# A change to a kernel

A Trainium2 kernel in raw Bass for eight cores. Each change is traced through the code before it is run; then its result is given, and at the end why.

## The inputs

From the reference program:

~~~python
kernel_name = 'mk_recurrent_d1_jaxref_1024_8ab2b6'
def setup_inputs(seed: int = 0):
    np.random.seed(seed)
    _w = jnp.asarray
    def _L0_attn_setup():
        import jax, jax.numpy as jnp
        import numpy as np
        D_MODEL = 1024
        NUM_HEADS = 16
        D_K = D_MODEL // NUM_HEADS
        ROPE_THETA = 10000.0
        def _apply_rope(t):
            S, dk = (t.shape[-2], t.shape[-1])
            inv_freq = 1.0 / ROPE_THETA ** (jnp.arange(0, dk, 2) / dk)
            angles = jnp.outer(jnp.arange(S), inv_freq)
            cos = jnp.repeat(jnp.cos(angles), 2, axis=-1).astype(t.dtype)
            sin = jnp.repeat(jnp.sin(angles), 2, axis=-1).astype(t.dtype)
            t_even = t[..., 0::2]
            t_odd = t[..., 1::2]
            t_rot = jnp.stack([-t_odd, t_even], axis=-1).reshape(t.shape)
            return t * cos + t_rot * sin
        key = jax.random.key(seed)
        kx, kq, kk, kv, ko = jax.random.split(key, 5)
        B, S = (4, 2048)
        std = (2.0 / (D_MODEL + D_MODEL)) ** 0.5
        def w(k):
            return jax.random.truncated_normal(k, -3.0, 3.0, (D_MODEL, D_MODEL), jnp.float32) * std
        return {'x': jax.random.normal(kx, (B, S, D_MODEL), jnp.float32), 'Wq': w(kq), 'Wk': w(kk), 'Wv': w(kv), 'Wo': w(ko)}
    _L0_attn_in = _L0_attn_setup()
    def _L0_ffn_setup():
        import jax, jax.numpy as jnp
        import numpy as np
        B, S, H, F, G = (8, 2048, 1024, 4096, 128)
        EPS = 1e-05
        def _dequant(q, scales, g):
            K, N = q.shape
            w = (q.astype(jnp.float32) - 128.0).reshape(K // g, g, N) * scales[:, None, :]
            return w.reshape(K, N)
        key = jax.random.key(seed)
        ks = jax.random.split(key, 8)
        x = jax.random.normal(ks[0], (B, S, H), dtype=jnp.float32)
        ln_gamma = jnp.ones((H,), jnp.float32)
        ln_beta = jnp.zeros((H,), jnp.float32)
        fc1_q = jax.random.randint(ks[1], (H, F), 0, 256, dtype=jnp.int32)
        fc2_q = jax.random.randint(ks[2], (F, H), 0, 256, dtype=jnp.int32)
        fc1_scales = jax.random.uniform(ks[3], (H // G, F), jnp.float32) * 0.02 + 0.001
        fc2_scales = jax.random.uniform(ks[4], (F // G, H), jnp.float32) * 0.02 + 0.001
        fc1_bias = jax.random.normal(ks[5], (F,), jnp.float32) * 0.02
        fc2_bias = jax.random.normal(ks[6], (H,), jnp.float32) * 0.02
        return {'x': x, 'ln_gamma': ln_gamma, 'ln_beta': ln_beta, 'fc1_q': fc1_q, 'fc1_scales': fc1_scales, 'fc1_bias': fc1_bias, 'fc2_q': fc2_q, 'fc2_scales': fc2_scales, 'fc2_bias': fc2_bias}
    _L0_ffn_in = _L0_ffn_setup()
    _d = {
        "L0_attn_x": _L0_attn_in["x"],
        "L0_attn_Wq": _L0_attn_in["Wq"],
        "L0_attn_Wk": _L0_attn_in["Wk"],
        "L0_attn_Wv": _L0_attn_in["Wv"],
        "L0_attn_Wo": _L0_attn_in["Wo"],
        "L0_ffn_ln_gamma": _L0_ffn_in["ln_gamma"],
        "L0_ffn_ln_beta": _L0_ffn_in["ln_beta"],
        "L0_ffn_fc1_q": _L0_ffn_in["fc1_q"],
        "L0_ffn_fc1_scales": _L0_ffn_in["fc1_scales"],
        "L0_ffn_fc1_bias": _L0_ffn_in["fc1_bias"],
        "L0_ffn_fc2_q": _L0_ffn_in["fc2_q"],
        "L0_ffn_fc2_scales": _L0_ffn_in["fc2_scales"],
        "L0_ffn_fc2_bias": _L0_ffn_in["fc2_bias"],
    }
    _x0 = _d["L0_attn_x"]
    _d["L0_attn_x"] = jax.random.normal(jax.random.fold_in(jax.random.key(seed), 1), (8, 2048, 1024), dtype=_x0.dtype)
    del _x0
    return _d
~~~

## The kernel

This version passes the check below. Parts that the changes do not touch are left out, as marked.

~~~python
import numpy as np
import ml_dtypes
from contextlib import ExitStack
import concourse.bass as bass
import concourse.mybir as mybir
from concourse.bass_utils import run_bass_kernel_spmd
F32 = mybir.dt.float32
BF16 = mybir.dt.bfloat16
I32 = mybir.dt.int32
AF = mybir.ActivationFunctionType
ALU = mybir.AluOpType
AX = mybir.AxisListType
S = 2048
D = 1024
H = 16
DK = 64
F = 4096
NT = S // 128
NCH = D // 128
NFC = F // 128
NP = H // 2
EPS = 1e-5
LN8 = float(np.log(0.125))
BASE = 16896
TOP = 229344
class Eng:
    def __init__(self, sem):
        self.sem = sem
        self.n = 0
        self.items = []
        self.seen = {}
    def do(self, fn):
        self.items.append(fn)
    def tick(self, fn):
        self.n += 1
        self.items.append(lambda e: fn(e).then_inc(self.sem, 1))
        return (self.sem, self.n)
    def wait(self, *toks):
        for tok in toks:
            if tok is None:
                continue
            sem, v = tok
            if self.seen.get(sem.num, 0) >= v:
                continue
            self.seen[sem.num] = v
            self.items.append(lambda e, sem=sem, v=v: e.wait_ge(sem, v))
    def dma(self, slot, out, in_):
        slot.n += 16
        self.items.append(lambda e: e.dma_start(out=out, in_=in_).then_inc(slot.sem, 16))
        return (slot.sem, slot.n)
class Slot:
    def __init__(self, sem):
        self.sem = sem
        self.n = 0
def fap(t, dims, offset=0):
    return bass.AP(t, offset, [[t.shape[1], 128]] + [list(d) for d in dims])
def build_nc():
    nc = bass.Bass("TRN2", target_bir_lowering=False)
    nc.sbuf_base = TOP
    x_d = nc.dram_tensor("x", [S, D], F32, kind="ExternalInput")
    wq_d = nc.dram_tensor("wq", [NP * 128, D], F32, kind="ExternalInput")
    wk_d = nc.dram_tensor("wk", [NP * 128, D], F32, kind="ExternalInput")
    wv_d = nc.dram_tensor("wv", [D, D], F32, kind="ExternalInput")
    wo_d = nc.dram_tensor("wo", [D, D], F32, kind="ExternalInput")
    gam_d = nc.dram_tensor("ln_gamma", [128, NCH], F32, kind="ExternalInput")
    bet_d = nc.dram_tensor("ln_beta", [128, NCH], F32, kind="ExternalInput")
    q1_d = nc.dram_tensor("fc1_q", [NFC * 128, D], I32, kind="ExternalInput")
    s1_d = nc.dram_tensor("fc1_scales", [NFC, D], F32, kind="ExternalInput")
    b1_d = nc.dram_tensor("fc1_bias", [128, NFC], F32, kind="ExternalInput")
    q2_d = nc.dram_tensor("fc2_q", [F, D], I32, kind="ExternalInput")
    s2_d = nc.dram_tensor("fc2_scales", [NFC, D], F32, kind="ExternalInput")
    b2_d = nc.dram_tensor("fc2_bias", [D], F32, kind="ExternalInput")
    ths_d = nc.dram_tensor("ths", [128, S], F32, kind="ExternalInput")
    thc_d = nc.dram_tensor("thc", [128, S], F32, kind="ExternalInput")
    idn_d = nc.dram_tensor("ident", [128, 128], F32, kind="ExternalInput")
    msk_d = nc.dram_tensor("cmask", [128, 128], F32, kind="ExternalInput")
    out_d = nc.dram_tensor("out", [S, D], F32, kind="ExternalOutput")
    y_d = nc.dram_tensor("y_spill", [8 * 128, NFC * 256], BF16, kind="Internal")
    w1_d = nc.dram_tensor("w1_deq", [NFC * 128, D], BF16, kind="Internal")
    w2_d = nc.dram_tensor("w2_deq", [F, D], BF16, kind="Internal")
    g2_d = nc.dram_tensor("g2_row", [16, 128], F32, kind="Internal")
    def at(name, cols, dt, off):
        return nc.alloc_sbuf_tensor_at(name, [128, cols], dt, offset=off).ap().tensor
    pos = [BASE]
    def const(name, cols, dt, size):
        off = pos[0]
        pos[0] += (cols * size + 31) // 32 * 32
        return at(name, cols, dt, off)
# ... lines 89 to 93 left out
    idn_f = const("idn_f", 128, F32, 4)
    msk = const("msk", 128, BF16, 2)
    ones64 = const("ones64", 64, BF16, 2)
    hsel = const("hsel", 32, BF16, 2)
    ones_row = const("ones_row", 128, BF16, 2)
# ... lines 99 to 106 left out
    ln8 = const("ln8", 1, F32, 4)
    nm = const("nm", 2, F32, 4)
    nm2 = const("nm2", 4, F32, 4)
    stb = const("stb", 2, BF16, 2)
    negub = const("negub", NP, F32, 4)
    def region(size):
        off = pos[0]
        pos[0] += size
        assert pos[0] <= TOP, pos[0]
        return off
    RA, RB, RC = region(32768), region(32768), region(32768)
    RD = region(16384)
    RE = region(20480)
    RF = region(12288)
    RG = region(18432)
    RH = region(8192)
    RI = region(8192)
    RK = region(20480)
    xn = at("xn", NCH * S, BF16, RA)
    v_tm = at("v_tm", NT * D, BF16, RB)
    o_fm = at("o_fm", NP * S, BF16, RC)
    qb = [[at(f"qk{i}{j}", S, BF16, RD + 8192 * i + 4096 * j) for j in range(2)] for i in range(2)]
    raw = [at(f"raw{j}", S, BF16, RE + 4096 * j) for j in range(2)]
    swp = [at(f"swp{j}", S, BF16, RE + 8192 + 4096 * j) for j in range(2)]
    sq = at("sq", S, BF16, RE + 16384)
# ... lines 132 to 134 left out
    cos_t = at("cos_t", S, BF16, RI)
    sin_t = at("sin_t", S, BF16, RI + 4096)
# ... lines 137 to 143 left out
    xnb = [at(f"xnb{i}", D, BF16, RK + 16384 + 2048 * i) for i in range(2)]
    wv = [at(f"wv{p}", NCH * 256, BF16, RC + 4096 * (4 + p)) for p in range(4)]
    ths = at("ths_sb", S, F32, RG)
    thc = at("thc_sb", S, F32, RG + 8192)
    g2_rep = at("g2_rep", S, BF16, RI)
    w2a = at("w2a", 16 * D, BF16, RB)
    w2b = at("w2b", 16 * D, BF16, RD)
    w1t = [at(f"w1t{i}", D, BF16, RH + 2048 * i) for i in range(4)]
# ... lines 152 to 157 left out
    with ExitStack() as es:
        def sem(name):
            return es.enter_context(nc.semaphore(name))
        PE, VE, SC, GP, SP = (Eng(sem(n)) for n in ("cPE", "cVE", "cSC", "cGP", "cSP"))
        def slot(name):
            return Slot(sem(name))
        ps = [es.enter_context(nc.psum_tensor(f"ps{i}", [128, 1024], F32)) for i in range(4)]
        fb = [ps[3][:, 0:512], ps[3][:, 512:1024]]
        sl_c, sl_cp, sl_cm = slot("sC"), slot("sCP"), slot("sCM")
        sl_x = [slot(f"sX{i}") for i in range(8)]
        sl_s0 = [slot(f"sS0{i}") for i in range(4)]
        sl_th = slot("sTH")
        sl_wv = [slot(f"sWV{i}") for i in range(4)]
        sl_w = [slot(f"sW{i}") for i in range(2)]
        sl_sw = [slot(f"sSW{i}") for i in range(2)]
        sl_dl = [slot(f"sDL{i}") for i in range(3)]
# ... lines 174 to 184 left out
        heavy = [False]
        def later(n, fn):
            put_off.append((now[0] + n, fn))
        def step():
            now[0] += 1
            heavy[0] = False
            due = [p for p in put_off if p[0] <= now[0]]
            for p in due:
                put_off.remove(p)
            for p in due:
                p[1]()
# ... lines 196 to 203 left out
        t_eps = GP.tick(lambda e: e.memset(eps[:], EPS))
        GP.wait(t_eps)
        GP.do(lambda e: e.memset(hsel[0:64, 0:1], 1.0))
        t_gp0 = GP.tick(lambda e: e.memset(hsel[64:128, 1:2], 1.0))
        def load_wqk(m, wait=None):
            GP.wait(wait)
            GP.dma(sl_w[m % 2], wqk[m % 2][0][:], wq_d[128 * m:128 * (m + 1), :])
            return GP.dma(sl_w[m % 2], wqk[m % 2][1][:], wk_d[128 * m:128 * (m + 1), :])
# ... lines 212 to 214 left out
        def load_x(t):
            if t >= 8:
                SP.wait(t_xn[t - 8])
            t_x[t] = SP.dma(sl_x[t % 8], xbuf[t % 8][:], x_d[128 * t:128 * (t + 1), :])
# ... lines 219 to 231 left out
        def norm(t):
            xb, xo = xbuf[t % 8], xnb[t % 2]
            VE.wait(t_r1[t])
            tok = VE.tick(lambda e: e.tensor_scalar(
                nb[:, t:t + 1], mv[:, 2 * t:2 * t + 1], r1[:, t:t + 1], -1.0, ALU.mult, ALU.mult))
            SC.wait(tok, t_T.get(t - 2))
            t_xn[t] = SC.tick(lambda e: e.activation(
                xo[:], xb[:], AF.Identity, bias=nb[:, t:t + 1], scale=r1[:, t:t + 1]))
        def transp(t):
            xo = xnb[t % 2]
            pt = fb[t % 2].bitcast(BF16)
            PE.wait(t_xn[t], t_idn, t_ev.get(t - 2))
            for fc in range(NCH):
                fn = (lambda fc: lambda e: e.transpose(
                    pt[:, 128 * fc:128 * (fc + 1)], xo[:, 128 * fc:128 * (fc + 1)], idn[:]))(fc)
                if fc < NCH - 1:
                    PE.do(fn)
                else:
                    t_T[t] = PE.tick(fn)
        def to_xn(t):
            pt = fb[t % 2].bitcast(BF16)
            SC.wait(t_T[t])
            t_ev[t] = SC.tick(lambda e: e.activation(
                fap(xn, [[S, NCH], [1, 128]], offset=128 * t),
                pt.rearrange("p (a b) -> p a b", b=128), AF.Copy))
        f_free = {0: None, 1: None}
        f_next = [0]
        t_raw, t_sq, t_nq, t_swap, t_rope = {}, {}, {}, {}, {}
        t_sqf = [None]
        t_last_s = {}
        t_unit = {}
        t_wv, t_v, t_vmm = {}, {}, {}
        t_nm, t_neg, t_row, t_stb, t_trn = {}, {}, {}, {}, {}
        def take_bank():
            b = f_next[0] % 2
            f_next[0] += 1
            PE.wait(f_free[b])
            return b
        def side_bank():
            b = f_next[0] % 2
            PE.wait(f_free[b])
            return b
        def unit(m, j, tg, bank=None, free=None):
            state = {}
            def one(fc):
                if fc == 0:
                    if bank is None:
                        state["b"] = take_bank()
                        state["p"] = fb[state["b"]]
                    else:
                        PE.wait(free)
                        state["p"] = bank
                    PE.wait(t_wqk[m], t_ev[4 * tg + 3])
                p = state["p"]
                w = wqk[m % 2][j]
                fn = (lambda e: e.matmul(p, w[:, 128 * fc:128 * (fc + 1)],
                                         xn[:, S * fc + 512 * tg:S * fc + 512 * (tg + 1)],
                                         start=(fc == 0), stop=(fc == NCH - 1)))
                if fc < NCH - 1:
                    PE.do(fn)
                    return
                tok = PE.tick(fn)
                t_unit[(m, j, tg)] = tok
                VE.wait(tok, t_rope.get((m - 1, j)))
                t_raw[(m, j, tg)] = VE.tick(lambda e: e.tensor_copy(raw[j][:, 512 * tg:512 * (tg + 1)], p))
                if bank is None:
                    f_free[state["b"]] = t_raw[(m, j, tg)]
                if tg == 3:
                    swap(m, j)
                    square(m, j)
                    later(3 if m == 1 else 5, lambda: rope(m, j))
                    if j == 1 and m + 2 < NP:
                        t_wqk[m + 2] = load_wqk(m + 2, tok)
            return [(1.0, (lambda fc: lambda: one(fc))(fc)) for fc in range(NCH)]
        def load_wv(p):
            t_wv[p] = GP.dma(sl_wv[p], fap(wv[p], [[256, NCH], [1, 256]]),
                             bass.AP(wv_d, 256 * p, [[D, 128], [128 * D, NCH], [1, 256]]))
        def v_unit(p, t2, bank=None, free=None, put=None):
            state = {}
            def one(u, fc):
                t = 2 * t2 + u
                if (u, fc) == (0, 0):
                    if bank is None:
                        state["b"] = take_bank()
                        state["p"] = fb[state["b"]]
                    else:
                        PE.wait(free)
                        state["p"] = bank
                    PE.wait(t_wv[p], t_ev[2 * t2 + 1])
                z = state["p"]
                fn = (lambda e: e.matmul(
                    z[:, 256 * u:256 * (u + 1)], xn[:, S * fc + 128 * t:S * fc + 128 * (t + 1)],
                    wv[p][:, 256 * fc:256 * (fc + 1)], start=(fc == 0), stop=(fc == NCH - 1)))
                if (u, fc) != (1, NCH - 1):
                    PE.do(fn)
                    return
                tok = PE.tick(fn)
                t_vmm[p] = tok
                def out():
                    VE.wait(tok)
                    t_v[(p, t2)] = VE.tick(lambda e: e.tensor_copy(
                        fap(v_tm, [[D, 2], [1, 256]], offset=2 * D * t2 + 256 * p),
                        z.rearrange("p (a b) -> p a b", b=256)))
                    if bank is None:
                        f_free[state["b"]] = t_v[(p, t2)]
                if put is None:
                    out()
                else:
                    put(out)
            return [(0.5, (lambda u, fc: lambda: one(u, fc))(u, fc)) for u in range(2) for fc in range(NCH)]
        def swap(m, j):
            SP.wait(t_raw[(m, j, 3)], t_rope.get((m - 1, j)))
            for a, b in ((0, 32), (32, 0), (64, 96), (96, 64)):
                t_swap[(m, j)] = SP.dma(sl_sw[j], swp[j][a:a + 32, :], raw[j][b:b + 32, :])
        def square(m, j):
            VE.wait(t_raw[(m, j, 3)], t_sqf[0])
            t_sq[(m, j)] = VE.tick(lambda e: e.tensor_mul(sq[:], raw[j][:], raw[j][:]))
        def norm_mm(m, j):
            b = side_bank()
            src = sqb if (m, j) == (0, 1) else sq
            PE.wait(t_sq[(m, j)], t_gp0)
            for tg in range(4):
                fn = (lambda tg: lambda e: e.matmul(
                    ps[3][32 * tg:32 * (tg + 1), 512 * b:512 * (b + 1)], hsel[:],
                    src[:, 512 * tg:512 * (tg + 1)], start=True, stop=True,
                    tile_position=(0, 32 * tg), skip_group_check=True))(tg)
                if tg < 3:
                    PE.do(fn)
                else:
                    tok = PE.tick(fn)
            if src is sq:
                t_sqf[0] = tok
            VE.wait(tok)
            if j == 0:
                VE.wait(t_trn.get(m - 1))
            t_nm[(m, j)] = VE.tick(lambda e: e.reduce_max(nm[:, j:j + 1], fb[b], axis=AX.X))
            f_free[b] = t_nm[(m, j)]
        def bound_rows(m):
            b = side_bank()
            PE.wait(t_nm[(m, 0)], t_nm[(m, 1)], t_c)
            PE.do(lambda e: e.transpose(ps[3][0:1, 512 * b:512 * b + 128], nm[:, 0:1], idn_f[:]))
            tok = PE.tick(lambda e: e.transpose(ps[3][0:1, 512 * b + 128:512 * b + 256], nm[:, 1:2], idn_f[:]))
            t_trn[m] = tok
            VE.wait(tok)
            tok = VE.tick(lambda e: e.reduce_max(
                nm2[0:1, 0:2], ps[3][0:1, 512 * b:512 * b + 256].rearrange("p (a b) -> p a b", b=128), axis=AX.X))
            f_free[b] = tok
            VE.wait(tok)
            tok = VE.tick(lambda e: e.tensor_scalar(
                nm2[0:1, 2:3], nm2[0:1, 0:1], nm2[0:1, 1:2], 1e-18, ALU.mult, ALU.max))
            SC.wait(tok, t_gp0)
            tok = SC.tick(lambda e: e.activation(nm2[0:1, 3:4], nm2[0:1, 2:3], AF.Ln))
            SC.wait(tok)
            tok = SC.tick(lambda e: e.activation(nm2[0:1, 2:3], nm2[0:1, 3:4], AF.Exp, scale=0.5,
                                                 bias=ln8[0:1, 0:1]))
            VE.wait(tok)
            t_stb[m] = VE.tick(lambda e: e.tensor_scalar(
                stb[0:1, 0:1], nm2[0:1, 2:3], 1.0, -1.0, ALU.add, ALU.mult))
        def bound_bc(m):
            b = side_bank()
            PE.wait(t_stb[m])
            tok = PE.tick(lambda e: e.matmul(fb[b][:, 0:1], ones_row[0:1, :], stb[0:1, 0:1], start=True, stop=True))
            VE.wait(tok)
            t_neg[m] = VE.tick(lambda e: e.tensor_copy(negub[:, m:m + 1], fb[b][:, 0:1]))
            f_free[b] = t_neg[m]
        def rope(m, j):
            def by_sin():
                heavy[0] = True
                VE.wait(t_swap[(m, j)], t_cos)
                VE.do(lambda e: e.tensor_mul(swp[j][:], swp[j][:], sin_t[:]))
            def by_cos():
                heavy[0] = True
                tok = VE.tick(lambda e: e.tensor_mul(raw[j][:], raw[j][:], cos_t[:]))
                later(max(1, 1 + 20 * (m - 1) - now[0]), lambda: add(tok))
            def add(tok):
                heavy[0] = True
                VE.wait(tok, t_last_s.get(m - 2))
                t_rope[(m, j)] = VE.tick(lambda e: e.tensor_add(qb[m % 2][j][:], raw[j][:], swp[j][:]))
            by_sin()
            later(1, by_cos)
        load_wv(0)
        for t in range(1, 8):
            load_x(t)
        load_c = [(idn_f, idn_d[:]), (gam, gam_d[:]), (bet, bet_d[:]), (b1, b1_d[:]),
# ... lines 416 to 419 left out
        def qk0(j, tg):
            p = ps[2][:, 512 * j:512 * (j + 1)]
            PE.wait(t_wqk[0], t_ev[4 * tg + 3], t_raw.get((0, j, tg - 1)))
            for fc in range(NCH):
                fn = (lambda fc: lambda e: e.matmul(
                    p, wqk[0][j][:, 128 * fc:128 * (fc + 1)], xn[:, S * fc + 512 * tg:S * fc + 512 * (tg + 1)],
                    start=(fc == 0), stop=(fc == NCH - 1)))(fc)
                if fc < NCH - 1:
                    PE.do(fn)
                else:
                    tok = PE.tick(fn)
            t_unit[(0, j, tg)] = tok
        def raw0(j, tg):
            VE.wait(t_unit[(0, j, tg)])
            t_raw[(0, j, tg)] = VE.tick(lambda e: e.tensor_copy(
                raw[j][:, 512 * tg:512 * (tg + 1)], ps[2][:, 512 * j:512 * (j + 1)]))
            SP.wait(t_raw[(0, j, tg)])
            for a, b in ((0, 32), (32, 0), (64, 96), (96, 64)):
                t_s0[tg] = SP.dma(sl_s0[tg], swp[j][a:a + 32, 512 * tg:512 * (tg + 1)],
                                  raw[j][b:b + 32, 512 * tg:512 * (tg + 1)])
        t_rope0 = {}
        def square0(tg):
            lo, hi = 512 * tg, 512 * (tg + 1)
            for j in range(2):
                dst = (sq, sqb)[j]
                VE.wait(t_raw[(0, j, tg)])
                t_sq[(0, j)] = VE.tick((lambda j, dst: lambda e: e.tensor_mul(
                    dst[:, lo:hi], raw[j][:, lo:hi], raw[j][:, lo:hi]))(j, dst))
        def rope0(tg):
            lo, hi = 512 * tg, 512 * (tg + 1)
            VE.wait(t_s0[tg], t_cos)
            toks = []
            for j in range(2):
                VE.do((lambda j: lambda e: e.tensor_mul(swp[j][:, lo:hi], swp[j][:, lo:hi], sin_t[:, lo:hi]))(j))
                toks.append(VE.tick((lambda j: lambda e: e.tensor_mul(
                    raw[j][:, lo:hi], raw[j][:, lo:hi], cos_t[:, lo:hi]))(j)))
            for j in range(2):
                VE.wait(toks[j])
                t_rope[(0, j)] = VE.tick((lambda j: lambda e: e.tensor_add(
                    qb[0][j][:, lo:hi], raw[j][:, lo:hi], swp[j][:, lo:hi]))(j))
            t_rope0[tg] = t_rope[(0, 1)]
        def v0(t2, put):
            for _, fn in v_unit(0, t2, bank=ps[t2 % 2][:, 0:512], free=t_v.get((0, t2 - 2)), put=put):
                fn()
        for t in range(NT + 2):
# ... lines 465 to 476 left out
            if t == 12:
                GP.wait(t_x[12])
                load_wv(1)
                t_wqk[1] = load_wqk(1)
# ... lines 481 to 512 left out
        def g2_chain():
            VE.wait(t_c, t_r1[NT - 1])
            tok = VE.tick(lambda e: e.tensor_mul(g2t[:], r1[:], r1[:]))
            VE.wait(tok)
            tok = VE.tick(lambda e: e.tensor_mul(g2t[:], g2t[:], fap(mv, [[2, NT]], offset=1)))
            SC.wait(tok)
            tok = SC.tick(lambda e: e.activation(lnv[:], g2t[:], AF.Ln, bias=eps[:, 0:1]))
            SC.wait(tok)
            tok = SC.tick(lambda e: e.activation(g2t[:], lnv[:], AF.Exp, scale=-0.5))
            t_g2t[0] = tok
            VE.do(lambda e: e.tensor_scalar_mul(b2h[:], b2h[:], 0.5))
        def g2_row():
            b = side_bank()
            PE.wait(t_g2t[0], t_c)
            tok = PE.tick(lambda e: e.transpose(ps[3][0:16, 512 * b:512 * b + 128], g2t[:, 0:16], idn_f[:]))
            VE.wait(tok)
            tok = VE.tick(lambda e: e.tensor_copy(g2b[0:16, :], ps[3][0:16, 512 * b:512 * b + 128]))
            f_free[b] = tok
            SP.wait(tok)
            t_row[0] = SP.dma(sl_g, g2_d[:], g2b[0:16, :])
        g2_chain()
        order = [("v", 1, range(0, 4)), ("q", 1, None), ("q", 2, None), ("v", 1, range(4, 8)), ("q", 3, None), ("q", 4, None),
                 ("v", 2, range(8)), ("q", 5, None), ("q", 6, None), ("v", 3, range(8)), ("q", 7, None)]
        extra = [(0.0, (1.0, lambda: norm_mm(0, 0))), (4.0, (1.0, lambda: norm_mm(0, 1))),
                 (9.0, (0.2, lambda: bound_rows(0))), (20.0, (0.1, lambda: bound_bc(0))),
                 (44.0, (0.1, lambda: g2_row()))]
        units = []
        at_pos = 0.0
        for what, m, part in order:
            if what == "q":
                extra.append((at_pos + 38, (1.0, (lambda m: lambda: norm_mm(m, 0))(m))))
                extra.append((at_pos + 70, (1.0, (lambda m: lambda: norm_mm(m, 1))(m))))
                extra.append((at_pos + 76, (0.2, (lambda m: lambda: bound_rows(m))(m))))
                extra.append((at_pos + 84, (0.1, (lambda m: lambda: bound_bc(m))(m))))
                for j in range(2):
                    for tg in range(4):
                        units += unit(m, j, tg)
            else:
                for t2 in part:
                    units += v_unit(m, t2)
            at_pos += 64 if what == "q" else 8 * len(part)
        fill = []
        at_pos = 0.0
        while units or extra:
            if extra and (extra[0][0] <= at_pos or not units):
# ... lines 558 to 566 left out
        def fill_to(target):
            while fill and filled[0] + 0.5 * fill[0][0] <= target:
                cost, fn = fill.pop(0)
                filled[0] += cost
                fn()
# ... lines 572 to 575 left out
        n_att = 48
        t_dl, t_dv, t_ds = {}, {}, {}
        on_set = {}
        t_free0 = [t_xn[NT - 1], t_T[NT - 1], t_T[NT - 2], t_cos]
        def dq_set(k):
            return k % 3 if k < n_att else k % 2
        def dq_load(k):
            w, c = jobs[k]
            qd, sd = ((q1_d, s1_d), (q2_d, s2_d))[w]
            i = dq_set(k)
            if i in on_set:
                SP.wait(t_dv[on_set[i]])
            else:
                SP.wait(*t_free0)
            on_set[i] = k
            SP.dma(sl_dl[i], dqi[i][:], qd[128 * c:128 * (c + 1), :])
            t_dl[k] = SP.dma(sl_dl[i], dqs[i][:], bass.AP(sd, c * D, [[0, 128], [1, D]]))
        t_dso = {}
        def dq_do(k, dst=None):
            i = dq_set(k)
            out = dqo[i][:] if dst is None else dst
            VE.wait(t_dl[k], *t_free0)
            if dst is None:
                VE.wait(t_dso.get(i))
            t_dv[k] = VE.tick(lambda e: e.scalar_tensor_tensor(
                out, dqi[i][:], -128.0, dqs[i][:], ALU.add, ALU.mult))
        def dq_store(k):
            w, c = jobs[k]
            i = dq_set(k)
            SP.wait(t_dv[k])
            t_ds[k] = SP.dma(sl_ds[i], (w1_d, w2_d)[w][128 * c:128 * (c + 1), :], dqo[i][:])
            t_dso[i] = t_ds[k]
        def dq_next(k):
            dq_do(k)
            def after():
                dq_store(k)
                if k + 3 < n_att:
                    dq_load(k + 3)
            later(1, after)
        t_s, t_p, t_pfree = {}, {}, {}
        t_bank = [None, None]
        at_next = []
        t_o = {}
# ... lines 619 to 621 left out
        def scores(m, qg, kt):
# ... lines 623 to 626 left out
            qa, ka = qb[m % 2]
            if m == 0:
                PE.wait(t_rope0[qg])
            else:
                PE.wait(t_rope[(m, 0)], t_rope[(m, 1)])
            PE.wait(t_exp_bank[half])
            if m == 0 and kt < 2:
# ... lines 634 to 646 left out
        def probs(m, qg, kt, tok):
# ... lines 648 to 652 left out
            used[0] += 1
            slot_of[(m, qg, kt)] = u
            p = pbuf[u]
            SC.wait(tok, t_neg[m], t_pfree.get(u))
            tok = SC.tick(lambda e: e.activation(
                fap(p, [[512, 2], [1, n]], offset=off), fap(z, [[512, 2], [1, n]], offset=off),
                AF.Exp, bias=negub[:, m:m + 1], scale=0.125))
            t_exp_bank[half] = tok
            t_p[(m, qg, kt)] = tok
        def mask(m, qg, kt):
            off = 128 * (kt - 4 * qg)
            p = pbuf[slot_of[(m, qg, kt)]]
            VE.wait(t_p[(m, qg, kt)], t_msk)
            t_p[(m, qg, kt)] = VE.tick(lambda e: e.tensor_mul(
                fap(p, [[512, 2], [1, 128]], offset=off), fap(p, [[512, 2], [1, 128]], offset=off),
                fap(msk, [[0, 2], [1, 128]])))
        def values(m, qg, c):
            K = 4 * qg + 4
            PE.wait(t_v[(m // 2, c)])
            for what in range(2):
                for kt in (2 * c, 2 * c + 1):
                    off = max(0, 128 * (kt - 4 * qg))
                    p = pbuf[slot_of[(m, qg, kt)]]
                    PE.wait(t_p[(m, qg, kt)])
                    if kt == 0:
                        PE.wait(t_bank[what])
                    for jj in range(2):
                        at_v = 1024 * kt + 64 * (2 * m + jj)
                        w = v_tm[:, at_v:at_v + 64] if what == 0 else ones64[:]
                        fn = (lambda what, jj, kt, p, off, w: lambda e: e.matmul(
                            ps[2][64 * jj:64 * (jj + 1), 512 * what + off:512 * (what + 1)], w,
                            p[:, 512 * jj + off:512 * (jj + 1)], start=(kt == 0), stop=(kt == K - 1),
                            tile_position=(0, 64 * jj), skip_group_check=True))(what, jj, kt, p, off, w)
                        if (what, kt, jj) == (1, 2 * c + 1, 1):
                            tok = PE.tick(fn)
                        else:
                            PE.do(fn)
            for kt in (2 * c, 2 * c + 1):
                t_pfree[slot_of[(m, qg, kt)]] = tok
            if 2 * c + 2 == K:
                group_end(m, qg, tok)
        def group_end(m, qg, tok):
            g = 4 * m + qg
            i = g % 2
            SC.wait(tok, t_o.get(g - 2))
            t_bank[1] = SC.tick(lambda e: e.activation(linv[i][:], ps[2][:, 512:1024], AF.Ln))
            SC.wait(t_bank[1])
            t_li = SC.tick(lambda e: e.activation(linv[i][:], linv[i][:], AF.Exp, scale=-1.0))
            def scale():
                VE.wait(t_li)
                VE.wait(t_xn[NT - 1])
                if m >= 4:
                    VE.wait(t_vmm[m - 4])
                t_o[g] = VE.tick(lambda e: e.tensor_mul(
                    o_fm[:, S * m + 512 * qg:S * m + 512 * (qg + 1)], ps[2][:, 0:512], linv[i][:]))
                t_bank[0] = t_o[g]
            at_next.append(scale)
        kinds = []
        for m in range(NP):
            for qg in range(4):
                for c in range(2 * qg + 2):
                    w = 1.8 if c == 2 * qg + 1 else 3.0 if c == 2 * qg else 3.2
                    kinds.append((m, qg, c, w + (5.5 if c == 0 else 0.5 if c == 1 else 0.0)))
        last_fill = 20 * (NP - 1) - 7
        weight = sum(k[3] for k in kinds[:last_fill])
        t_h = {}
        t_g2 = [None]
        def load_g2():
            GP.wait(t_row[0], t_rope[(NP - 1, 1)])
            t_g2[0] = GP.dma(sl_gr, g2_rep[:], bass.AP(g2_d, 0, [[0, 128], [1, S]]))
        def make_h(fc):
            VE.wait(t_g2[0], t_c, t_unit[(NP - 1, 1, 3)])
            tok = VE.tick(lambda e: e.tensor_mul(xn[:, S * fc:S * (fc + 1)], xn[:, S * fc:S * (fc + 1)], g2_rep[:]))
            VE.wait(tok)
            t_h[fc] = VE.tick(lambda e: e.tensor_scalar(
                xn[:, S * fc:S * (fc + 1)], xn[:, S * fc:S * (fc + 1)], gam[:, fc:fc + 1], bet[:, fc:fc + 1],
                ALU.mult, ALU.add))
        t_w1, t_c1 = {}, {}
        def load_w1(f):
            if f < 4:
                SP.wait(t_unit[(NP - 1, 1, 3)])
            else:
                SP.wait(t_c1[f - 4])
            if f < 3:
                SP.wait(t_ds[NFC - 1], t_ds[NFC - 2], t_ds[NFC - 3])
            t_w1[f] = SP.dma(sl_w1[f % 4], w1t[f % 4][:], w1_d[128 * f:128 * (f + 1), :])
        done = 0
        run = 0.0
        prev = None
        ns = len(kinds)
        for s, (m, qg, c, w) in enumerate(kinds):
            step()
            if s == 1:
                rope0(3)
                for k in range(3):
                    dq_load(k)
            if s in (3, 5, 7):
                GP.wait(t_last_s[0])
                if s == 3:
                    t_wqk[2] = load_wqk(2, t_unit[(0, 1, 3)])
                else:
                    load_wv(2 if s == 5 else 3)
            for fn in at_next:
                fn()
            at_next.clear()
            if prev and prev[2] >= 2 * prev[1]:
                for kt in (2 * prev[2], 2 * prev[2] + 1):
                    mask(prev[0], prev[1], kt)
            if s > 3 and done < n_att and (n_att * (s + 1)) // (ns - 8) > done and (
                    not heavy[0] or (n_att * (s + 1)) // (ns - 8) > done + 1):
                dq_next(done)
                done += 1
# ... lines 765 to 774 left out
            if c > 0:
                values(*prev)
            prev = (m, qg, c)
            if s == ns - 20:
                load_g2()
            if ns - 18 <= s < ns - 2 and (s - ns + 18) % 2 == 0:
                make_h((s - ns + 18) // 2)
            if s == ns - 4:
                for f in range(3):
                    load_w1(f)
        step()
        for kt in (2 * prev[2], 2 * prev[2] + 1):
            mask(prev[0], prev[1], kt)
        values(*prev)
        for fn in at_next:
# ... lines 790 to 798 left out
        t_s_free, t_z_free, t_o_out, t_fin, t_xt, t_sd = {}, {}, {}, {}, {}, {}
        def load_y(g):
            i = g % 3
            if g == 0:
                SP.wait(t_dv[len(jobs) - 1], t_ys[NFC - 4])
                t_y[g] = SP.dma(sl_y[i], ybuf[i][:, 0:256 * (NFC - 3)], y_d[0:128, 0:256 * (NFC - 3)])
                return
            if g < 3:
                SP.wait(t_c1[NFC - 1])
            else:
                SP.wait(t_z[2 * (g - 3) + 1])
            SP.wait(t_ys[NFC - 1], t_ys[NFC - 2], t_ys[NFC - 3])
            t_y[g] = SP.dma(sl_y[i], ybuf[i][:], y_d[128 * g:128 * (g + 1), :])
# ... lines 812 to 817 left out
        for f in range(NFC):
            if f + 3 < NFC:
                load_w1(f + 3)
            if f == 0:
                GP.wait(t_o[31], t_ds[n_att - 1], t_ds[n_att - 2], t_ds[n_att - 3])
                SP.wait(t_att, t_ds[n_att - 1], t_ds[n_att - 2], t_ds[n_att - 3])
                VE.wait(t_att)
                for k in range(n_att, n_att + 2):
                    dq_load(k)
            if 18 <= f < 26:
                GP.wait(t_c1[f - 2])
                t_wo = GP.dma(sl_wo, wo[:, 1024 * (f - 18):1024 * (f - 17)], wo_d[128 * (f - 18):128 * (f - 17), :])
            if f < 16:
# ... lines 831 to 837 left out
            for tg in range(4):
# ... lines 839 to 844 left out
                for fc in range(NCH):
                    if f == 0 and tg == 0:
                        PE.wait(t_h[fc])
                    fn = (lambda k, fc, f, tg: lambda e: e.matmul(
                        ring[k], w1t[f % 4][:, 128 * fc:128 * (fc + 1)],
# ... lines 850 to 853 left out
                    else:
                        tok = PE.tick(fn)
                SC.wait(tok, t_ys.get(f - 3), t_c)
                if f < 3:
                    SC.wait(t_att)
# ... lines 859 to 864 left out
            t_ys[f] = SP.dma(sl_ys[f % 3], bass.AP(y_d, 256 * f, [[NFC * 256, 128], [128 * NFC * 256, 8], [1, 256]]),
                             fap(yst[f % 3], [[256, 8], [1, 256]]))
        def load_xt(t):
            SP.wait(t_fin.get(t - 2), t_h[NCH - 1])
            t_xt[t] = SP.dma(sl_xt[t % 2], xt[t % 2][:], x_d[128 * t:128 * (t + 1), :])
        def out_proj(t):
            z = ps[2 - 2 * (t % 2)]
            PE.wait(t_wo, t_o[31], t_s_free.get(t - 2), t_bank[0], t_bank[1], t_ring[2], t_ring[3], t_ring[0], t_ring[1])
            for hf in range(2):
                for fc in range(NCH):
                    fn = (lambda hf, fc: lambda e: e.matmul(
                        z[:, 512 * hf:512 * (hf + 1)], o_fm[:, S * fc + 128 * t:S * fc + 128 * (t + 1)],
                        wo[:, 1024 * fc + 512 * hf:1024 * fc + 512 * (hf + 1)],
                        start=(fc == 0), stop=(fc == NCH - 1)))(hf, fc)
                    if (hf, fc) == (1, NCH - 1):
                        t_sd[t] = PE.tick(fn)
                    else:
                        PE.do(fn)
        def fc2(t):
            g, i = t // 2, (t // 2) % 3
            z = ps[3 - 2 * (t % 2)]
            sp = ps[2 - 2 * (t % 2)]
            PE.wait(t_y[g], t_w2, t_dv[len(jobs) - 1], t_z_free.get(t - 2), f_free[0], f_free[1])
            u = t % 2
            xx, ff = xt[u], tf[u]
            VE.wait(t_xt[t], t_o_out.get(t - 2), t_c1[NFC - 1])
            tok = VE.tick(lambda e: e.tensor_scalar(ff[:], xx[:], mv[:, 2 * t:2 * t + 1], r1[:, t:t + 1],
                                                    ALU.subtract, ALU.mult))
# ... lines 893 to 948 left out
_CONST_CACHE = {}
def _constants():
# ... lines 951 to 955 left out
    def wrap(a):
        a = (a + np.pi) % (2 * np.pi) - np.pi
        return np.clip(a, -3.1415925, 3.1415925).astype(np.float32)
    s = wrap(ang)
    _CONST_CACHE.update(
        ths=np.concatenate([-s, s, -s, s], axis=0),
        thc=np.tile(wrap(ang + np.pi / 2), (4, 1)),
# ... lines 963 to 972 left out
    def pairs(w):
        w = np.asarray(w, np.float32)[:, c["wperm"]].reshape(NCH, 128, NP, 128)
        return np.ascontiguousarray(w.transpose(2, 1, 0, 3).reshape(NP * 128, D))
# ... lines 976 to 997 left out
~~~

## The check

Each version is built for the chip and then run in the instruction-level simulator with its race detector on. The run must end, and the outputs must be finite and agree with the reference within bounds. A version can fail by a data race, a semaphore race, a deadlock, NaN or inf, wrong values, a read of memory that it has not written, or a refusal by the build. The simulator fills memory that was never written with NaN and refuses most reads of bytes that still belong to an earlier tile.

## Change 1, to the kernel above

~~~diff
--- before.py
+++ after.py
@@ -109,6 +109,9 @@
     nm2 = const("nm2", 4, F32, 4)
     stb = const("stb", 2, BF16, 2)
     negub = const("negub", NP, F32, 4)
+    nm7 = const("nm7", 4, F32, 4)
+    run7 = const("run7", 4, F32, 4)
+    negub7 = const("negub7", 4, F32, 4)
     def region(size):
         off = pos[0]
         pos[0] += size
@@ -145,7 +148,7 @@
     wv = [at(f"wv{p}", NCH * 256, BF16, RC + 4096 * (4 + p)) for p in range(4)]
     ths = at("ths_sb", S, F32, RG)
     thc = at("thc_sb", S, F32, RG + 8192)
-    g2_rep = at("g2_rep", S, BF16, RI)
+    g2_rep = at("g2_rep", S, BF16, RG + 14336)
     w2a = at("w2a", 16 * D, BF16, RB)
     w2b = at("w2b", 16 * D, BF16, RD)
     w1t = [at(f"w1t{i}", D, BF16, RH + 2048 * i) for i in range(4)]
@@ -166,6 +169,7 @@
         sl_c, sl_cp, sl_cm = slot("sC"), slot("sCP"), slot("sCM")
         sl_x = [slot(f"sX{i}") for i in range(8)]
         sl_s0 = [slot(f"sS0{i}") for i in range(4)]
+        sl_s7 = [slot(f"sS7{i}") for i in range(4)]
         sl_th = slot("sTH")
         sl_wv = [slot(f"sWV{i}") for i in range(4)]
         sl_w = [slot(f"sW{i}") for i in range(2)]
@@ -284,11 +288,14 @@
                     PE.wait(t_wqk[m], t_ev[4 * tg + 3])
                 p = state["p"]
                 w = wqk[m % 2][j]
-                fn = (lambda e: e.matmul(p, w[:, 128 * fc:128 * (fc + 1)],
-                                         xn[:, S * fc + 512 * tg:S * fc + 512 * (tg + 1)],
-                                         start=(fc == 0), stop=(fc == NCH - 1)))
+                for r in (0, 64):
+                    fn = (lambda r: lambda e: e.matmul(
+                        p[r:r + 64, :], w[:, 128 * fc + r:128 * fc + r + 64],
+                        xn[:, S * fc + 512 * tg:S * fc + 512 * (tg + 1)], start=(fc == 0), stop=(fc == NCH - 1),
+                        tile_position=(0, r), skip_group_check=True))(r)
+                    if (fc, r) != (NCH - 1, 64):
+                        PE.do(fn)
                 if fc < NCH - 1:
-                    PE.do(fn)
                     return
                 tok = PE.tick(fn)
                 t_unit[(m, j, tg)] = tok
@@ -296,10 +303,12 @@
                 t_raw[(m, j, tg)] = VE.tick(lambda e: e.tensor_copy(raw[j][:, 512 * tg:512 * (tg + 1)], p))
                 if bank is None:
                     f_free[state["b"]] = t_raw[(m, j, tg)]
-                if tg == 3:
+                if m == NP - 1:
+                    quarter7(j, tg)
+                elif tg == 3:
                     swap(m, j)
                     square(m, j)
-                    later(3 if m == 1 else 5, lambda: rope(m, j))
+                    later(2 if m == 1 else 3 if m >= 5 else 5, lambda: rope(m, j))
                     if j == 1 and m + 2 < NP:
                         t_wqk[m + 2] = load_wqk(m + 2, tok)
             return [(1.0, (lambda fc: lambda: one(fc))(fc)) for fc in range(NCH)]
@@ -319,11 +328,14 @@
                         state["p"] = bank
                     PE.wait(t_wv[p], t_ev[2 * t2 + 1])
                 z = state["p"]
-                fn = (lambda e: e.matmul(
-                    z[:, 256 * u:256 * (u + 1)], xn[:, S * fc + 128 * t:S * fc + 128 * (t + 1)],
-                    wv[p][:, 256 * fc:256 * (fc + 1)], start=(fc == 0), stop=(fc == NCH - 1)))
+                for r in (0, 64):
+                    fn = (lambda r: lambda e: e.matmul(
+                        z[r:r + 64, 256 * u:256 * (u + 1)], xn[:, S * fc + 128 * t + r:S * fc + 128 * t + r + 64],
+                        wv[p][:, 256 * fc:256 * (fc + 1)], start=(fc == 0), stop=(fc == NCH - 1),
+                        tile_position=(0, r), skip_group_check=True))(r)
+                    if (u, fc, r) != (1, NCH - 1, 64):
+                        PE.do(fn)
                 if (u, fc) != (1, NCH - 1):
-                    PE.do(fn)
                     return
                 tok = PE.tick(fn)
                 t_vmm[p] = tok
@@ -409,6 +421,77 @@
                 t_rope[(m, j)] = VE.tick(lambda e: e.tensor_add(qb[m % 2][j][:], raw[j][:], swp[j][:]))
             by_sin()
             later(1, by_cos)
+        t_s7, t_sq7, t_rope7, t_neg7, t_nm7, t_stb7 = {}, {}, {}, {}, {}, {}
+        def quarter7(j, tg):
+            lo, hi = 512 * tg, 512 * (tg + 1)
+            SP.wait(t_raw[(NP - 1, j, tg)], t_rope[(NP - 2, j)])
+            for a, b in ((0, 32), (32, 0), (64, 96), (96, 64)):
+                t_s7[tg] = SP.dma(sl_s7[tg], swp[j][a:a + 32, lo:hi], raw[j][b:b + 32, lo:hi])
+            VE.wait(t_sqf[0])
+            t_sq7[(tg, j)] = VE.tick(lambda e: e.tensor_mul(
+                sq[:, 512 * j:512 * (j + 1)], raw[j][:, lo:hi], raw[j][:, lo:hi]))
+            if j == 1:
+                later(3, lambda: products7(tg))
+        def products7(tg):
+            heavy[0] = True
+            lo, hi = 512 * tg, 512 * (tg + 1)
+            VE.wait(t_s7[tg], t_last_s[NP - 3])
+            toks = []
+            for j in range(2):
+                VE.do((lambda j: lambda e: e.tensor_mul(swp[j][:, lo:hi], swp[j][:, lo:hi], sin_t[:, lo:hi]))(j))
+                toks.append(VE.tick((lambda j: lambda e: e.tensor_mul(
+                    raw[j][:, lo:hi], raw[j][:, lo:hi], cos_t[:, lo:hi]))(j)))
+            for j in range(2):
+                VE.wait(toks[j])
+                t_rope7[tg] = VE.tick((lambda j: lambda e: e.tensor_add(
+                    qb[(NP - 1) % 2][j][:, lo:hi], raw[j][:, lo:hi], swp[j][:, lo:hi]))(j))
+            t_rope[(NP - 1, 1)] = t_rope7[tg]
+        def norm7(tg):
+            b = side_bank()
+            PE.wait(t_sq7[(tg, 0)], t_sq7[(tg, 1)])
+            for j in range(2):
+                fn = (lambda j: lambda e: e.matmul(
+                    ps[3][32 * j:32 * (j + 1), 512 * b:512 * (b + 1)], hsel[:], sq[:, 512 * j:512 * (j + 1)],
+                    start=True, stop=True, tile_position=(0, 32 * j), skip_group_check=True))(j)
+                if j == 0:
+                    PE.do(fn)
+                else:
+                    t_sqf[0] = PE.tick(fn)
+            VE.wait(t_sqf[0])
+            t_nm7[tg] = VE.tick(lambda e: e.reduce_max(nm7[0:64, tg:tg + 1], ps[3][0:64, 512 * b:512 * (b + 1)],
+                                                       axis=AX.X))
+            f_free[b] = t_nm7[tg]
+        def rows7(tg):
+            b = side_bank()
+            PE.wait(t_nm7[tg])
+            tok = PE.tick(lambda e: e.transpose(ps[3][0:1, 512 * b:512 * b + 64], nm7[0:64, tg:tg + 1],
+                                                idn_f[0:64, 0:64]))
+            VE.wait(tok)
+            new = run7[0:1, 0:2] if tg == 0 else run7[0:1, 2:4]
+            tok = VE.tick(lambda e: e.reduce_max(
+                new, ps[3][0:1, 512 * b:512 * b + 64].rearrange("p (a b) -> p a b", b=32), axis=AX.X))
+            f_free[b] = tok
+            VE.wait(tok)
+            if tg > 0:
+                tok = VE.tick(lambda e: e.tensor_max(run7[0:1, 0:2], run7[0:1, 0:2], run7[0:1, 2:4]))
+                VE.wait(tok)
+            tok = VE.tick(lambda e: e.tensor_scalar(
+                nm2[0:1, 2:3], run7[0:1, 0:1], run7[0:1, 1:2], 1e-18, ALU.mult, ALU.max))
+            SC.wait(tok)
+            tok = SC.tick(lambda e: e.activation(nm2[0:1, 3:4], nm2[0:1, 2:3], AF.Ln))
+            SC.wait(tok)
+            tok = SC.tick(lambda e: e.activation(nm2[0:1, 2:3], nm2[0:1, 3:4], AF.Exp, scale=0.5,
+                                                 bias=ln8[0:1, 0:1]))
+            VE.wait(tok)
+            t_stb7[tg] = VE.tick(lambda e: e.tensor_scalar(
+                stb[0:1, 0:1], nm2[0:1, 2:3], 1.0, -1.0, ALU.add, ALU.mult))
+        def bc7(tg):
+            b = side_bank()
+            PE.wait(t_stb7[tg])
+            tok = PE.tick(lambda e: e.matmul(fb[b][:, 0:1], ones_row[0:1, :], stb[0:1, 0:1], start=True, stop=True))
+            VE.wait(tok)
+            t_neg7[tg] = VE.tick(lambda e: e.tensor_copy(negub7[:, tg:tg + 1], fb[b][:, 0:1]))
+            f_free[b] = t_neg7[tg]
         load_wv(0)
         for t in range(1, 8):
             load_x(t)
@@ -531,8 +614,11 @@
             SP.wait(tok)
             t_row[0] = SP.dma(sl_g, g2_d[:], g2b[0:16, :])
         g2_chain()
-        order = [("v", 1, range(0, 4)), ("q", 1, None), ("q", 2, None), ("v", 1, range(4, 8)), ("q", 3, None), ("q", 4, None),
-                 ("v", 2, range(8)), ("q", 5, None), ("q", 6, None), ("v", 3, range(8)), ("q", 7, None)]
+        order = [("v", 1, range(0, 4)), ("q", 1, None), ("q", 2, None), ("v", 1, range(4, 6)),
+                 ("q", 3, None), ("v", 1, range(6, 8)), ("q", 4, None), ("v", 2, range(0, 6)),
+                 ("q", 5, None), ("v", 2, range(6, 8)), ("q", 6, None),
+                 ("v", 3, range(0, 6)), ("t", 0, None), ("t", 1, None),
+                 ("v", 3, range(6, 8)), ("t", 2, None), ("t", 3, None)]
         extra = [(0.0, (1.0, lambda: norm_mm(0, 0))), (4.0, (1.0, lambda: norm_mm(0, 1))),
                  (9.0, (0.2, lambda: bound_rows(0))), (20.0, (0.1, lambda: bound_bc(0))),
                  (44.0, (0.1, lambda: g2_row()))]
@@ -540,17 +626,26 @@
         at_pos = 0.0
         for what, m, part in order:
             if what == "q":
-                extra.append((at_pos + 38, (1.0, (lambda m: lambda: norm_mm(m, 0))(m))))
+                extra.append((at_pos + 42, (1.0, (lambda m: lambda: norm_mm(m, 0))(m))))
                 extra.append((at_pos + 70, (1.0, (lambda m: lambda: norm_mm(m, 1))(m))))
                 extra.append((at_pos + 76, (0.2, (lambda m: lambda: bound_rows(m))(m))))
                 extra.append((at_pos + 84, (0.1, (lambda m: lambda: bound_bc(m))(m))))
                 for j in range(2):
                     for tg in range(4):
                         units += unit(m, j, tg)
+                at_pos += 64
+            elif what == "t":
+                extra.append((at_pos + 22, (0.5, (lambda m: lambda: norm7(m))(m))))
+                extra.append((at_pos + 27, (0.1, (lambda m: lambda: rows7(m))(m))))
+                extra.append((at_pos + 34, (0.1, (lambda m: lambda: bc7(m))(m))))
+                for j in range(2):
+                    units += unit(NP - 1, j, m)
+                at_pos += 16
             else:
                 for t2 in part:
                     units += v_unit(m, t2)
-            at_pos += 64 if what == "q" else 8 * len(part)
+                at_pos += 8 * len(part)
+        extra.sort(key=lambda x: x[0])
         fill = []
         at_pos = 0.0
         while units or extra:
@@ -627,6 +722,8 @@
             qa, ka = qb[m % 2]
             if m == 0:
                 PE.wait(t_rope0[qg])
+            elif m == NP - 1:
+                PE.wait(t_rope7[qg])
             else:
                 PE.wait(t_rope[(m, 0)], t_rope[(m, 1)])
             PE.wait(t_exp_bank[half])
@@ -653,10 +750,11 @@
             used[0] += 1
             slot_of[(m, qg, kt)] = u
             p = pbuf[u]
-            SC.wait(tok, t_neg[m], t_pfree.get(u))
+            bias = negub7[:, qg:qg + 1] if m == NP - 1 else negub[:, m:m + 1]
+            SC.wait(tok, t_neg7[qg] if m == NP - 1 else t_neg[m], t_pfree.get(u))
             tok = SC.tick(lambda e: e.activation(
                 fap(p, [[512, 2], [1, n]], offset=off), fap(z, [[512, 2], [1, n]], offset=off),
-                AF.Exp, bias=negub[:, m:m + 1], scale=0.125))
+                AF.Exp, bias=bias, scale=0.125))
             t_exp_bank[half] = tok
             t_p[(m, qg, kt)] = tok
         def mask(m, qg, kt):
@@ -712,13 +810,14 @@
             for qg in range(4):
                 for c in range(2 * qg + 2):
                     w = 1.8 if c == 2 * qg + 1 else 3.0 if c == 2 * qg else 3.2
-                    kinds.append((m, qg, c, w + (5.5 if c == 0 else 0.5 if c == 1 else 0.0)))
-        last_fill = 20 * (NP - 1) - 7
+                    w += 5.5 if c == 0 else 0.5 if c == 1 else 0.0
+                    kinds.append((m, qg, c, 1.15 * w if m == 0 else w))
+        last_fill = 144
         weight = sum(k[3] for k in kinds[:last_fill])
         t_h = {}
         t_g2 = [None]
         def load_g2():
-            GP.wait(t_row[0], t_rope[(NP - 1, 1)])
+            GP.wait(t_row[0])
             t_g2[0] = GP.dma(sl_gr, g2_rep[:], bass.AP(g2_d, 0, [[0, 128], [1, S]]))
         def make_h(fc):
             VE.wait(t_g2[0], t_c, t_unit[(NP - 1, 1, 3)])
@@ -741,6 +840,12 @@
         prev = None
         ns = len(kinds)
         for s, (m, qg, c, w) in enumerate(kinds):
+            if prev and prev[2] >= 2 * prev[1]:
+                for kt in (2 * prev[2], 2 * prev[2] + 1):
+                    mask(prev[0], prev[1], kt)
+            for fn in at_next:
+                fn()
+            at_next.clear()
             step()
             if s == 1:
                 rope0(3)
@@ -752,12 +857,6 @@
                     t_wqk[2] = load_wqk(2, t_unit[(0, 1, 3)])
                 else:
                     load_wv(2 if s == 5 else 3)
-            for fn in at_next:
-                fn()
-            at_next.clear()
-            if prev and prev[2] >= 2 * prev[1]:
-                for kt in (2 * prev[2], 2 * prev[2] + 1):
-                    mask(prev[0], prev[1], kt)
             if s > 3 and done < n_att and (n_att * (s + 1)) // (ns - 8) > done and (
                     not heavy[0] or (n_att * (s + 1)) // (ns - 8) > done + 1):
                 dq_next(done)
@@ -775,10 +874,10 @@
             if c > 0:
                 values(*prev)
             prev = (m, qg, c)
-            if s == ns - 20:
+            if s == 100:
                 load_g2()
-            if ns - 18 <= s < ns - 2 and (s - ns + 18) % 2 == 0:
-                make_h((s - ns + 18) // 2)
+            if ns - 12 <= s < ns - 4:
+                make_h(s - ns + 12)
             if s == ns - 4:
                 for f in range(3):
                     load_w1(f)
@@ -819,7 +918,7 @@
             if f + 3 < NFC:
                 load_w1(f + 3)
             if f == 0:
-                GP.wait(t_o[31], t_ds[n_att - 1], t_ds[n_att - 2], t_ds[n_att - 3])
+                GP.wait(t_o[31], t_ds[n_att - 1], t_ds[n_att - 2], t_ds[n_att - 3], t_h[NCH - 1])
                 SP.wait(t_att, t_ds[n_att - 1], t_ds[n_att - 2], t_ds[n_att - 3])
                 VE.wait(t_att)
                 for k in range(n_att, n_att + 2):
@@ -865,7 +964,7 @@
             t_ys[f] = SP.dma(sl_ys[f % 3], bass.AP(y_d, 256 * f, [[NFC * 256, 128], [128 * NFC * 256, 8], [1, 256]]),
                              fap(yst[f % 3], [[256, 8], [1, 256]]))
         def load_xt(t):
-            SP.wait(t_fin.get(t - 2), t_h[NCH - 1])
+            SP.wait(t_fin.get(t - 2), t_h[NCH - 1], t_rope7[3])
             t_xt[t] = SP.dma(sl_xt[t % 2], xt[t % 2][:], x_d[128 * t:128 * (t + 1), :])
         def out_proj(t):
             z = ps[2 - 2 * (t % 2)]
~~~

### Trace

1. Hunks in order.
 - Constants `nm7`, `run7`, `negub7`: 16 bytes each, padded to 32, 96 bytes per partition.
 - `g2_rep` moves from RI to RG+14336, ending at RG+18432, exactly the region's end.
 - `sl_s7`: four new DMA semaphores.
 - `unit`: each matmul becomes two 64-column tiles; head pair 7 calls `quarter7`; rope delays become 2, 3 or 5.
 - `v_unit`: the same split.
 - New `quarter7`, `products7`, `norm7`, `rows7`, `bc7` over `raw`, `swp`, `sq`, `qb[1]`, `run7`, `nm2`, `stb` and the side banks.
 - `order`/`extra` rearranged and sorted.
 - `scores`/`probs` take `t_rope7`, `t_neg7` for m=7.
 - Weights, `last_fill` 144, `load_g2` at s=100, `make_h` at s=148..155; masks and `at_next` before `step()`; added waits on `t_h` and `t_rope7[3]`.

2. Matmul split. For fc=0, r=0 and r=64 both go to `PE.do`; for fc=7, r=0 goes to `do` and r=64 leaves the loop as `fn` for `PE.tick`. Outputs `p[0:64]` and `p[64:128]` match tile positions (0,0) and (0,64). The two share a bank but not a quadrant. The Trainium skill's PSUM page says a `first_mm` clears bits only in the quadrants written, so the r=64 start leaves the r=0 group intact. In `v_unit`, u=1 starts after u=0 has finished all eight chunks. Both halves sum the same eight products. Closed.

3. Fill positions. q6 covers 448..512, v3 0..5 ends at 560, t0 560..576, t1 576..592, v3 6..7 to 608, t2 608..624, t3 624..640. norm7 sits at 582, 598, 630, 646; rows7 at 587, 603, 635, 651; bc7 at 594, 610, 642, 658. Does `norm7(0)` precede the first t1 square, which overwrites `sq[:,0:512]`? t1 j=0 ends at 584, after 582, so `t_sqf[0]` is the norm7(0) token. t2 j=0 ends at 616 > 598; t3 j=0 at 632 > 630. This holds if extras do not advance the position, and the old `norm_mm(7,1)` at +70 needs that too, since its square is made at +64. Closed by `VE.wait(t_sqf[0])`.

4. `stb` and `nm2`. bc7(0) at 594 precedes rows7(1) at 603, and VE waited for the broadcast matmul before copying, so `stb` is free. `nm2[2:3]` is rewritten after VE waited for the ScalarE Exp of the previous round. `run7[2:4]` is written before `tensor_max` reads it, with `VE.wait(tok)` between. Running maxima cover keys 0..tg, all that causal group tg uses. Closed.

5. `norm7` operands: 32-column `hsel` into partitions 0..31 and 32..63, reduced to `nm7[0:64]`, transposed with `idn_f[0:64,0:64]` into one row of 64, regrouped by 32. Shapes agree, and only written rows are read.

6. `quarter7`, by machine order on VE. In `unit`: `t_raw[(m, j, tg)] = VE.tick(... tensor_copy(raw[j][:, 512*tg:...], p))`. Directly after it `quarter7(j, tg)` runs. `SP.wait(t_raw[...], ...)` protects the swap DMAs. On VE it then emits `VE.wait(t_sqf[0])` followed by `tensor_mul(sq[...], raw[j][:, lo:hi], raw[j][:, lo:hi])`. Is there a VE wait on the copy just issued? `t_sqf[0]` is a PE token of an earlier norm matmul, not the copy's cVE count.

7. Trip tg=0, j=0: the wait is for norm_mm(6,1), which predates this copy. Trip tg=0, j=1: same token, so `seen` drops the wait and the multiply follows the copy back to back. Middle trip tg=1, j=0: it waits for norm7(0), which reads `sq` of quarter 0 and says nothing about `raw[:,512:1024]`. Last trip tg=3, j=1: the token is norm7(2), already seen. No trip has an ordering wait.

8. Does queue order close it? The Trainium skill's VectorE page says the DRAIN does not make a same-engine read-after-write safe: the tail of a tile the previous op wrote was read stale, and a semaphore or an intervening op removes that. Here no other VE operation lies between. By contrast `square` had `VE.wait(t_raw[(m, j, 3)], t_sqf[0])` and `square0` has `VE.wait(t_raw[(0, j, tg)])`; the new code lost the first token. The pair write `raw[j]` / read `raw[j]` is therefore unordered, eight times.

9. `products7`: `VE.wait(t_s7[tg])` is the count 128 after eight DMAs on one semaphore, so all of both j's swaps have landed before `raw` and `swp` change. `t_last_s[5]` frees `qb[1]`. The adds wait for the cosine products, emitted after the sine ones. Closed.

10. Lookups at build. The total is 677 over a weight of about 607; the fill start lies in left-out lines, so exact steps are approximate. t0 ends near s=124, giving `t_rope7[0]` near 127 against use at 140; t3 ends near 140, giving `t_rope7[3]` near 143 against 152; `bc7(3)` lands by 144. Tokens exist before every printed wait, and each wait names an earlier-emitted token, so no cycle forms.

11. `g2_rep` shares 2048 bytes with `thc`. Other RG tenants are in left-out lines and are not judged; the added `t_h[NCH - 1]` wait on GP covers later weight loads. `make_h` waits for `t_unit[(7,1,3)]`, after v3 in PE order, so `xn` is free. The constant space total cannot be formed.

12. Weighing: scheduling, bounds and tile splits hold where printed. The certain fault is the missing self-wait between the PSUM copy into `raw` and the square, present on every schedule and met at head pair 7's first quarter. With the race detector on, the forecast is a data race on `raw`.

Verdict before the run: it fails with a data race (chance of passing: 5 in 100).

### Result

The version failed with a data race.

~~~text
RaceCondition: Single-core race (core 0)
READ(raw0_76) without proper synchronization with prior op WRITE(raw0_76) which is DVE instruction #439, but this READ is only synchronized with DVE instructions through #437.
Prior Instruction I-2950 : DVE TensorCopy out=[dt.bfloat16@raw0_76_set:[[2048, 128], [1, 512]]] in=[dt.float32@ps3_set:[[1024, 128], [1, 512]]]  update:S[cVE]++1
Current Instruction I-2951 : DVE TensorTensor out=[dt.bfloat16@sq_80_set:[[2048, 128], [1, 512]]] in=[dt.bfloat16@raw0_76_set:[[2048, 128], [1, 512]], dt.bfloat16@raw0_76_set:[[2048, 128], [1, 512]]] op=AluOpType.mult  update:S[cVE]++1
~~~

## Trying a fix

Steps 6 to 8 found it: I-2950, DVE instruction #439, is the `tensor_copy` into `raw[0]`, and I-2951 is `quarter7`'s square, synchronized only through #437. The square must wait for `t_raw[(NP - 1, j, tg)]`; the other new printed VE reads have their waits.

~~~diff
--- before.py
+++ after.py
@@ -428,5 +428,5 @@
             for a, b in ((0, 32), (32, 0), (64, 96), (96, 64)):
                 t_s7[tg] = SP.dma(sl_s7[tg], swp[j][a:a + 32, lo:hi], raw[j][b:b + 32, lo:hi])
-            VE.wait(t_sqf[0])
+            VE.wait(t_raw[(NP - 1, j, tg)], t_sqf[0])
             t_sq7[(tg, j)] = VE.tick(lambda e: e.tensor_mul(
                 sq[:, 512 * j:512 * (j + 1)], raw[j][:, lo:hi], raw[j][:, lo:hi]))
~~~

The token is the count of the copy emitted just before, so all eight squares become ordered after their copies, and no cycle or new space arises. `t_sqf[0]` still guards the rewrite of `sq`. The remaining risk is a fault hidden behind this one, mainly the new place of `g2_rep` among RG tenants in left-out lines, or a late broadcast. The printed tokens and bank waits for head pair 7 hold, so passing is likely. Chance of passing: 86 in 100.

The patched version passed the check.

The run confirms that the missing wait on `t_raw` was the fault and that the left-out lines hid no second one the check reports; the patched version was not run on a chip. The patch cures the fault: each of the eight squares starts after its own copy completes. It gives up only the unsafe overlap of that pair and keeps the whole change. No other printed place needs the same mend.

## Why change 1 failed

The rule of the check is that a VectorE operation which reads what an earlier one wrote needs proper synchronization with it, for example a wait on the writer's count or on a later VectorE count. It comes from the message and from the Trainium skill's VectorE page. Before the change `square` and `square0` waited for `t_raw`.

The page's stale cases are a scalar statistic and a tile's tail; a full-width read from column 0 is not among them, so damage on a chip is possible but not shown.

The trace in hindsight. The verdict before the run was right. Steps 6 to 8 decided it, with the right pair, the right engine and the right missing token; the eight occurrences recount as four quarters times two j.

Step 7 is false in one detail: for tg=1, j=0 it says "it waits for norm7(0)". No wait is emitted there, since `norm7` already did `VE.wait(t_sqf[0])` and the unit's later cPE token was awaited before the copy. The first trip drops it likewise. `sq` stays protected by those other waits, and the finding is unaffected.

The fill positions and the weight of about 607 recount correctly. Steps 10 and 11 rested partly on left-out lines. The patched version leaves those parts unchanged and passed, so the simulator accepts them.

To carry over. When a whole-buffer operation is replaced by a per-quarter one placed directly behind its producer on VectorE, check that a wait on the producer's own token, or on a later count of the same engine, moved with it; a wait on another engine's older token does not order that pair and may be dropped by `seen`.
